# Max-pool graph layer followed by a top-two mixture-of-experts feed-forward

A Trainium2 kernel in raw Bass, and a series of changes to it. Each change is traced through the code, then its result is given.

The kernel runs as four blocks of hand-synchronised engine programs, and its node rows take up 25 tiles of 128 rows. The first block normalises and projects the node rows and stores them to `h_dram`; the second gathers one row per edge in 26 groups of 16 columns, keeps a running maximum in `run`, stores it to `run_dram`, and splits the expert weights into parts in the same loop. The third block adds the neighbour product, normalises again, and builds the expert queues as a sum of one-hot products in `ps[:, TQ, 0:QCOLS]`, with two turns of `oh_row` and `oh_col` slots. The fourth gathers queued tokens, runs the experts and adds the weighted rows into `out`. Counting semaphores order the engines; some start with a credit (`CREDIT`, `NG`, `G`) so that the first uses of a ring of buffers need no special case.

## The inputs

The reference program's inputs, by name, type and shape:

~~~text
x: float32 [3125, 256]
src: int32 [53125]
dst: int32 [53125]
edge_weight1: float32 [53125, 1]
L0_gnn_W_pool: float32 [256, 256]
L0_gnn_b_pool: float32 [256]
L0_gnn_W_self: float32 [256, 256]
L0_gnn_b_self: float32 [256]
L0_gnn_W_neigh: float32 [256, 256]
L0_gnn_b_neigh: float32 [256]
L0_ffn_Wg: float32 [256, 8]
L0_ffn_bg: float32 [8]
L0_ffn_W1: float32 [8, 256, 1024]
L0_ffn_b1: float32 [8, 1024]
L0_ffn_W2: float32 [8, 1024, 256]
L0_ffn_b2: float32 [8, 256]
~~~

## The kernel

This version passes the check below. Parts that the changes do not touch are left out, as marked.

~~~python
import concourse.bass as bass
from concourse import mybir
from contextlib import ExitStack
F32 = mybir.dt.float32
BF16 = mybir.dt.bfloat16
F16 = mybir.dt.float16
I32 = mybir.dt.int32
U32 = mybir.dt.uint32
ALU = mybir.AluOpType
ACT = mybir.ActivationFunctionType
AX = mybir.AxisListType
P = 128
N, D = 3125, 256
KD = D // P
NT = -(-N // P)
TAIL = N - (NT - 1) * P
E = 53125
COLS = 416
ETAIL = E - (P - 1) * COLS
G = 16
GROUPS = COLS // G
NEXP, HID = 8, 1024
KH = HID // P
CAP = NT * P
MOE_TILES = (2 * N + NEXP * (P - 1)) // P
QCOLS = NEXP * NT
XW = D + NEXP
SIGN = 2000
XSCALE = 1024.0
TOP = 13
EPS = 1e-5
NEG = -3.0e38
NOWHERE = 1.0e6
PAD_DST = 8191
NG = 4
PIECES = 8
RING = 4
TURNS = MOE_TILES // RING
CREDIT = 2
def gnn_moe(nc, x, src, dst, ew, Wp, bp, Ws, bs, Wn, bn, Wg, bg, W1, b1, W2, b2, out):
    ctx = ExitStack()
    with ctx:
        def sb(name, shape, dt=F32):
            return ctx.enter_context(nc.sbuf_tensor(name, shape, dt))
        def sem(name):
            return ctx.enter_context(nc.semaphore(name))
        def sems(name, n):
            return [sem(f"{name}{i}") for i in range(n)]
        h_dram = nc.dram_tensor("h_rows", (NT * P, D), F32).ap()
        run_dram = nc.dram_tensor("running_max", (P * COLS, D), F32).ap()
        x2_dram = nc.dram_tensor("ffn_in", (NT * P, XW), F32).ap()
        w2_split = nc.dram_tensor("w2_parts", (NEXP, P, 2 * KH * D), F16).ap()
# ... lines 53 to 55 left out
        ARENA = W2_AT + NEXP * KH * D
# ... lines 57 to 94 left out
        WCH = KD * HID
# ... lines 96 to 112 left out
        MIDDLE, LATE = 2, 1
# ... lines 114 to 177 left out
        end_f = sb("end_f", [P, NT])
        end_i = sb("end_i", [P, NT], I32)
        ei = sb("ei", [P, 2 * NG], I32)
        wm8 = sb("wm8", [P, PIECES])
        wm = sb("wm", [P, 2])
        wm1 = sb("wm1", [1, 2])
        sc1 = sb("sc1", [1, 2, 2])
        wsc = sb("wsc", [P, 2, 2])
        inv1 = sb("inv1", [P, NEXP])
        inv2 = sb("inv2", [P, NEXP])
        k1 = sb("k1", [P, NEXP])
        sh = sb("sh", [P, NEXP])
        k2 = sb("k2", [P, NEXP])
        code = sb("code", [P, NT])
        code_2 = sb("code_2", [P, 2, NT])
        distance = sb("distance", [P, 2, P], F16)
        bnd = sb("bnd", [P, 4, NEXP])
        q_tok = sb("q_tok", [P, QCOLS + MOE_TILES], I32)
        zrow = sb("zrow", [P, 32])
        tl = sb("tl", [1, 4, NEXP])
        tl_i = sb("tl_i", [1, NEXP], I32)
        tab_f = sb("tab_f", [1, 3, MOE_TILES])
        tab_e = sb("tab_e", [1, MOE_TILES + RING])
        pack_f = sb("pack_f", [1, TURNS])
        packs = sb("packs", [1, TURNS], I32)
        c_tab = sb("c_tab", [1, MOE_TILES], I32)
        ps = ctx.enter_context(nc.psum_tensor("ps", [P, 8, 512], F32))
        s_memx, s_eps, s_prep = sem("x_tail_zeroed"), sem("eps_set"), sem("edge_pads_set")
        s_const = sem("constants_made")
        s_memc = sem("constants_filled")
        s_st = sem("statistics_taken")
# ... lines 209 to 218 left out
        def linker(eng, base=None, s=s_dv, count=dv):
            def link(ins):
                count[0] += 1
                ins.then_inc(s, 1)
                eng.wait_ge(s, count[0] if base is None else base + count[0])
            return link
        s_past = sem("waits_passed")
        def settle(eng):
            eng.sem_inc(s_past, 1)
        def turns(eng, count):
            yield 0
            with eng.Fori(1, count) as it:
                yield it
        CHUNK = NT // 5
        FIRSTS = 2 * CHUNK
# ... lines 234 to 247 left out
        def flat(t):
            return t.rearrange("p t e -> p (t e)")
        def col(t, n):
            return t[:, bass.ds(n, 1)]
        def tile_of(t, n):
# ... lines 253 to 255 left out
        with nc.Block() as block:
            @block.sync
            def _(sp):
                def load(dst_ap, src_ap, s):
                    sp.dma_start(dst_ap, src_ap).then_inc(s, 16)
                for c in range(4):
                    load(xs[:, c * CHUNK:(c + 1) * CHUNK, 0:D], x_v[:, c * CHUNK:(c + 1) * CHUNK, :], s_x[c])
                sp.wait_ge(s_memx, 1)
                load(xs[:, 4 * CHUNK:NT - 1, 0:D], x_v[:, 4 * CHUNK:NT - 1, :], s_x[4])
                load(xs[0:TAIL, NT - 1, 0:D], x[(NT - 1) * P:N, :], s_x[4])
                sp.wait_ge(s_prep, 3)
                for t, a in ((src_i[:, 0:COLS], src.rearrange("(p c) -> p c", c=1)),
                             (dst_i, dst.rearrange("(p c) -> p c", c=1)), (w_e, ew)):
                    load(t[0:P - 1, :], a[0:(P - 1) * COLS, :].rearrange("(p c) o -> p (c o)", c=COLS), s_edge)
                    load(t[P - 1:P, 0:ETAIL], a[(P - 1) * COLS:E, :].rearrange("(p c) o -> p (c o)", c=ETAIL), s_edge)
                def store(n, q):
                    sp.wait_ge(s_hr, n + 1 + CREDIT)
                    sp.dma_start(tile_of(h_v, n), hr[:, q, :]).then_inc(s_hst[q], 16)
                with sp.Fori(0, NT // 2) as it:
                    for q in range(2):
                        store(it * 2 + q, q)
                store(NT - 1, 0)
                sp.wait_ge(s_hst[0], 16 * (NT // 2 + 1))
                sp.wait_ge(s_hst[1], 16 * (NT // 2))
                sp.wait_ge(s_edge, 16 * 6)
            @block.gpsimd
            def _(pool):
                pool.memset(src_i[:, :], 0).then_inc(s_prep, 1)
                pool.memset(dst_i[:, :], PAD_DST).then_inc(s_prep, 1)
                pool.memset(w_e[:, :], 0.0).then_inc(s_prep, 1)
                pool.memset(ident[:, :], 0.0).then_inc(s_memc, 1)
                pool.memset(ones[:, :], 1.0).then_inc(s_memc, 1)
                pool.memset(tri_lt[:, :], 1.0).then_inc(s_memc, 1)
                pool.memset(tri_le[:, :], 1.0).then_inc(s_memc, 1)
                pool.memset(valid[:, :], 1.0).then_inc(s_memc, 1)
                pool.wait_ge(s_memc, 5)
                pool.affine_select(out=ident[:, :], in_=ident[:, :], compare_op=ALU.not_equal, fill=1.0,
                                   base=0, pattern=[[-1, P]], channel_multiplier=1).then_inc(s_const, 1)
                pool.affine_select(out=tri_lt[:, :], in_=tri_lt[:, :], compare_op=ALU.is_gt, fill=0.0,
                                   base=0, pattern=[[1, P]], channel_multiplier=-1).then_inc(s_const, 1)
                pool.affine_select(out=tri_le[:, :], in_=tri_le[:, :], compare_op=ALU.is_ge, fill=0.0,
                                   base=0, pattern=[[1, P]], channel_multiplier=-1).then_inc(s_const, 1)
                pool.affine_select(out=valid[:, :], in_=valid[:, :], compare_op=ALU.is_ge, fill=0.0,
                                   base=N - 1, pattern=[[-P, NT]], channel_multiplier=-1).then_inc(s_const, 1)
                pool.iota(iota_r[:, :], [[1, P]], base=0, channel_multiplier=0,
                          allow_small_or_imprecise_dtypes=True).then_inc(s_const, 1)
                pool.iota(tok_f[:, :], [[P, NT]], base=0, channel_multiplier=1,
                          allow_small_or_imprecise_dtypes=True).then_inc(s_const, 1)
                pool.iota(pcol[:, :], [[0, 1]], base=-1, channel_multiplier=COLS,
                          allow_small_or_imprecise_dtypes=True).then_inc(s_const, 1)
            @block.vector
            def _(dve):
# ... lines 308 to 313 left out
                def stats(n):
                    dve.bn_stats(st[:, bass.ds(n, 1), :].rearrange("p a b -> p (a b)"), x_tile(n)).then_inc(s_st, 1)
                def statistics(a, b, turn):
                    dve.wait_ge(s_st, b)
                    moments(dve, link, a, b, s_var)
                    dve.wait_ge(s_std, turn)
                    dve.reciprocal(rstd[:, a:b], rstd[:, a:b]).then_inc(s_rstd, 1)
                    dve.wait_ge(s_rstd, turn)
                for c in range(2):
                    dve.wait_ge(s_x[c], 16)
# ... lines 324 to 326 left out
                def norm(n, q):
                    dve.wait_ge(s_tps, n - 1 + CREDIT)
                    dve.tensor_scalar(xn[:, q, :], x_tile(n), col(mean, n), col(rstd, n),
                                      ALU.subtract, ALU.mult).then_inc(s_xn, 1)
                def bias(n, q):
                    dve.wait_ge(s_y, n + 1 + CREDIT)
                    dve.wait_ge(s_hr, n - 1 + CREDIT)
# ... lines 334 to 353 left out
            def _(act):
# ... lines 355 to 367 left out
                def evac_weight(i):
                    act.wait_ge(s_wps, i + 1)
                    wT = (wpT, wsT, wnT[:, :, :])[i]
                    act.activation(wT.rearrange("p b o -> p (b o)"), ps[:, i, :], ACT.Copy).then_inc(s_wT, 1)
                def deviations(a, b, turn):
                    act.wait_ge(s_var, turn)
                    act.activation(rstd[:, a:b], var[:, a:b], ACT.Sqrt, bias=eps[:, 0:1]).then_inc(s_std, 1)
                act.wait_ge(s_eps, 2)
                act.activation(wm[:, 0:1], eps[:, 0:1], ACT.Sqrt)
# ... lines 377 to 383 left out
                def relu(it, n, q):
                    act.wait_ge(s_hs, n + 1 + CREDIT)
                    act.wait_ge(s_hst[q], 16 * it)
                    act.activation(hr[:, q, :], hs[:, q, :], ACT.Relu).then_inc(s_hr, 1)
                evac(0, 0)
                for it in turns(act, FIRSTS // 2 - 1):
# ... lines 390 to 401 left out
            def _(pe):
# ... lines 403 to 413 left out
                pe.wait_ge(s_wT, 1)
                def turn(n, q):
                    pe.wait_ge(s_xn, n + 1 + CREDIT)
                    pe.wait_ge(s_xT, n - 1 + CREDIT)
# ... lines 418 to 460 left out
        PIECE = WCH // PIECES
        INDEX_AT, HIGH_AT, BASE_AT = 1, 8, 11
        WLINKS = 4
        EXPONENT = 0xFF << 23
# ... lines 465 to 467 left out
        IOTA_H = iota_b[:, 0:32].unsqueeze(1).to_broadcast([P, G, 32])
        FIRST, LAST = 0, NEXP - 1
        BOTH, REST, NONE = 2, 1, 0
        def groups(eng, body):
            for it in turns(eng, NEXP):
                body(it, BOTH)
            body(NEXP, REST)
            with eng.Fori(NEXP + 1, GROUPS // 2) as it:
                body(it, NONE)
        def chunk_in_work(it, k, weights):
            if weights == BOTH:
                return not (it is FIRST and k == 0)
            return weights == REST and k == 0
        with nc.Block() as block:
            @block.sync
            def _(sp):
                def store_w2(it):
                    sp.wait_ge(s_wlo[1], it)
                    sp.dma_start(w2_split[bass.ds(it - 1, 1)].rearrange("e p k -> p (e k)"),
                                 w2st.rearrange("p a k -> p (a k)")).then_inc(s_w2s, 16)
                def load_weights(it, k):
                    sp.wait_ge(s_wlo[k], it)
                    w = (W1, W2)[k][bass.ds(it, 1)].rearrange("e (c p) h -> p (e c) h", p=P)
                    sp.dma_start(wst[:, k, :].rearrange("p (c h) -> p c h", c=(KD, KH)[k]), w)\
                      .then_inc(s_wld[k], 16)
                def body(it, weights):
                    for k in range(2):
                        g = it * 2 + k
                        for half in range(2):
                            sp.wait_ge(s_fold, g * G + G + (half + 1) * G // 2)
                            settle(sp)
                            if half == 1 and weights == BOTH and (k == 0 or it is not LAST):
                                load_weights(it + k, 1 - k)
                            sp.dma_start(run_v[:, bass.ds(g * G + half * G // 2, G // 2), :],
                                         run[:, k, half * G // 2:(half + 1) * G // 2, :]).then_inc(s_rst[k], 16)
                        if weights and k == 0 and it is not FIRST:
                            store_w2(it)
                load_weights(0, 0)
                for it in turns(sp, LAST):
                    body(it, BOTH)
                body(LAST, BOTH)
                body(NEXP, REST)
                with sp.Fori(NEXP + 1, GROUPS // 2) as it:
                    body(it, NONE)
                for k in range(2):
                    sp.wait_ge(s_rst[k], 32 * (GROUPS // 2))
                sp.wait_ge(s_w2s, 16 * NEXP)
            @block.gpsimd
            def _(pool):
                last_h, last_run = pool.to_reg(NT * P - 1), pool.to_reg(P * COLS - 1)
                pool.tensor_copy(idxg[:, 0, :], src_i[:, 0:G]).then_inc(s_idx, 1)
                with pool.Fori(0, GROUPS // 2) as it:
                    for k in range(2):
                        g = it * 2 + k
                        pool.wait_ge(s_idx, g + 1)
                        for s in range(G):
                            pool.wait_ge(s_scaled, g * G + s + 1)
                            settle(pool)
                            pool.indirect_dma_start(gath[:, s, :], None, h_dram,
                                                    bass.IndirectOffsetOnAxis(idxg[:, k, s:s + 1], 0),
                                                    bounds_check=last_h, oob_is_err=False)\
                                .then_inc(s_gat[s], 16)
                for k in range(2):
                    pool.wait_ge(s_rst[k], 32 * (GROUPS // 2))
                pool.wait_ge(s_fixi, 1)
                pool.indirect_dma_start(vrow[:, :], None, run_dram, bass.IndirectOffsetOnAxis(fix_i[:, 0:1], 0),
                                        bounds_check=last_run, oob_is_err=False).then_inc(s_v, 16)
                pool.wait_ge(s_cr, 1)
                pool.indirect_dma_start(run_dram, bass.IndirectOffsetOnAxis(fix_i[:, 0:1], 0), vfix[:, :], None,
                                        bounds_check=last_run, oob_is_err=False).then_inc(s_js, 16)
                pool.wait_ge(s_js, 16)
            @block.scalar
            def _(act):
                act.sem_inc(s_scaled, G)
                act.wait_ge(s_ep, 1)
                def high(e, k):
                    act.wait_ge(s_wsc, e * 2 + k + 1)
                    if k == 1:
                        act.wait_ge(s_w2s, e * 16)
                    part = w2st[:, 0, :] if k else w1_p[:, bass.ds(e, 1), 0, :].rearrange("p e k -> p (e k)")
                    act.activation(part, wst[:, k, :], ACT.Copy, scale=wsc[:, k, 0:1]).then_inc(s_whi[k], 1)
                def body(it, weights):
                    for k in range(2):
                        g = it * 2 + k
                        act.wait_ge(s_rst[k], it * 32)
                        act.wait_ge(s_fold, g * G + 1)
                        for s in range(G):
                            act.wait_ge(s_gat[s], g * 16 + 16)
                            act.activation(run[:, k, s, :], gath[:, s, :], ACT.Copy,
                                           scale=col(w_e, g * G + s)).then_inc(s_scaled, 1)
                            if s == 2:
                                act.wait_ge(s_btp, g + 1)
                                act.activation(xT[:, 0, :, :].rearrange("p c t -> p (c t)"), ps[:, 6, 0:D],
                                               ACT.Copy).then_inc(s_bxT, 1)
                            if s == HIGH_AT and chunk_in_work(it, k, weights):
                                high(it - 1 + k, 1 - k)
                groups(act, body)
                act.wait_ge(s_ct, 1)
                act.activation(stT.rearrange("p c t -> p (c t)"), ps[:, 0, 0:D], ACT.Copy).then_inc(s_cc, 1)
            @block.vector
            def _(dve):
# ... lines 569 to 633 left out
                def chunk_keep(it, k):
                    dve.wait_ge(s_wsb, it * 2 + k + 1)
                    dve.tensor_copy(wsc[:, k, :], ps[:, 7, 0:2]).then_inc(s_wsc, 1)
                    dve.tensor_copy(col((inv1, inv2)[k], it), ps[:, 7, 1:2]).then_inc(s_wsk, 1)
                def chunk_low(it, k, i):
                    if i == 0:
# ... lines 640 to 654 left out
                def chunk_before(it, k, s):
                    if s in (0, 1, 2, 5):
                        {0: chunk_floor, 1: chunk_exponent, 2: chunk_scale, 5: chunk_keep}[s](it, k)
                    elif s >= G - PIECES:
                        chunk_low(it, k, s - (G - PIECES))
                def body(it, weights):
                    for k in range(2):
                        g = it * 2 + k
                        dve.tensor_scalar(xn[:, 0, :], x_tile(g), col(mean, g), col(rstd, g),
                                          ALU.subtract, ALU.mult).then_inc(s_bxn, 1)
                        for s in range(G):
                            dve.wait_ge(s_scaled, g * G + s + 1 + G)
                            dve.wait_ge(s_fold, g * G + s + G)
                            before = run[:, k, s - 1, :] if s else run[:, 1 - k, G - 1, :]
                            dve.scalar_tensor_tensor(out=run[:, k, s, :], in0=before,
                                                     scalar=col(flag, g * G + s), in1=run[:, k, s, :],
                                                     op0=ALU.add, op1=ALU.max).then_inc(s_fold, 1)
                            if s == INDEX_AT:
                                dve.tensor_copy(idxg[:, 1 - k, :], src_i[:, bass.ds(g * G + G, G)])\
                                   .then_inc(s_idx, 1)
                            if s == 0:
                                dve.wait_ge(s_cnt, g)
                                hi = hi_f[:, bass.ds(g * G, G)].unsqueeze(2).to_broadcast([P, G, 32])
                                dve.tensor_tensor(oh_hi, hi, IOTA_H, ALU.is_equal)
                            last = dve.tensor_scalar(oh_lo[:, s, :], iota_b[:, :], col(lo_f, g * G + s), None,
                                                     ALU.is_equal)
                            if s == G - 1:
                                last.then_inc(s_oh, 1)
                            if weights == BOTH:
                                this_chunk(it, k, s)
                            if chunk_in_work(it, k, weights):
                                chunk_before(it - 1 + k, 1 - k, s)
                            if s == BASE_AT:
                                dve.wait_ge(s_by, g + 1)
                                dve.tensor_tensor(x_tile(g), x_tile(g), ps[:, 4, 0:D], ALU.add)\
                                   .then_inc(s_bx, 1)
# ... lines 691 to 730 left out
            def _(pe):
# ... lines 732 to 735 left out
                pe.matmul(ps[:, 1, 0:2 * P], ones[:, :], firstlast.rearrange("p a b -> p (a b)"),
                          start=True, stop=True).then_inc(s_flp, 1)
                pe.wait_ge(s_cb, 1)
                pe.matmul(ps[:, 2, 0:32], oh_lo[:, 0, :], oh_hi[:, 0, :], start=True, stop=False)\
                  .then_inc(s_cb, 1)
                def spread(e, k):
                    pe.wait_ge(s_wm1, (e * 2 + k) * 2 + 2)
                    pe.matmul(ps[:, 7, 0:2], ones[0:1, :], sc1[:, k, :], start=True, stop=True).then_inc(s_wsb, 1)
                def body(it, weights):
                    for k in range(2):
                        g = it * 2 + k
                        pe.wait_ge(s_bxn, g + 1)
                        for c in range(KD):
                            last = pe.transpose(ps[:, 6, c * P:(c + 1) * P], xn[:, 0, c * P:(c + 1) * P],
                                                ident[:, :])
                        last.then_inc(s_btp, 1)
                        pe.wait_ge(s_bxT, g + 1)
                        for c in range(KD):
                            pe.matmul(ps[:, 4, 0:D], xT[:, 0, c, :], wsT[:, c, :], start=(c == 0), stop=False)
                        pe.matmul(ps[:, 4, 0:D], ones[0:1, :], bsn_b[0:1, 0, :], start=False, stop=True)\
                          .then_inc(s_by, 1)
                        if chunk_in_work(it, k, weights):
                            spread(it - 1 + k, 1 - k)
                        if weights == BOTH:
                            pe.wait_ge(s_wmx, g + 1)
                            pe.matmul(ps[0:1, 5, 0:P], wm[:, k:k + 1], ident[:, :], start=True, stop=True)\
                              .then_inc(s_wmt, 1)
                        pe.wait_ge(s_oh, g + 1)
                        for s in range(G):
                            last = pe.matmul(ps[:, 2, 0:32], oh_lo[:, s, :], oh_hi[:, s, :],
                                             start=False, stop=False)
                        last.then_inc(s_cnt, 1)
                groups(pe, body)
                pe.wait_ge(s_cnt, GROUPS)
                pe.wait_ge(s_bx, GROUPS)
                pe.matmul(ps[:, 2, 0:32], ones[:, :], zrow[:, :], start=False, stop=True).then_inc(s_dgr, 1)
                pe.wait_ge(s_dg, 3)
                pe.matmul(ps[:, 3, 0:NT], tri_le[:, :], deg[:, :], start=True, stop=True)
                pe.matmul(ps[:, 3, 64:64 + NT], ones[:, :], deg[:, :], start=True, stop=True).then_inc(s_dsum, 1)
                pe.wait_ge(s_fold, COLS + G)
                for c in range(KD):
                    last = pe.transpose(ps[:, 0, c * P:(c + 1) * P], run[:, 1, G - 1, c * P:(c + 1) * P],
                                        ident[:, :])
                last.then_inc(s_ct, 1)
                pe.wait_ge(s_cs, 1)
                for c in range(KD):
                    last = pe.transpose(ps[:, 1, c * P:(c + 1) * P], stT[:, c, :], ident[:, :])
                last.then_inc(s_ct, 1)
        s_ei, s_ng = sem("end_index_ready"), sems("neigh_gathered", NG)
        s_ngm, s_ntp, s_nT = sem("neigh_masked"), sem("neigh_transposed"), sem("neighT_ready")
        s_ny, s_x1, s_x1s = sem("neigh_product"), sem("x1_ready"), sem("x1_stored")
        s_nst, s_var2, s_std2 = sem("statistics2_taken"), sem("variances2_ready"), sem("deviations2_ready")
        s_x2, s_x2k = sem("x2_ready"), sem("x2_kept")
        s_x2p, s_x2T, s_x2s = sem("x2_transposed"), sem("x2T_ready"), sem("x2_stored")
        s_gu = sem("gate_product")
        s_r = sem("routing_vector_chain")
        s_dif, s_th, s_wd = sem("top2_difference"), sem("tanh_ready"), sem("dense_weights_ready")
        s_mem, s_rk = sem("members_ready"), sem("ranks_ready")
        s_hf, s_ds, s_or = sem("slot_halves_ready"), sem("distances_ready"), sem("row_one_hots_ready")
        s_z, s_oq, s_qm, s_qd = (sem("queue_constants_ready"), sem("queue_one_hots_ready"), sem("queue_product"),
                                 sem("queues_complete"))
        s_w = sem("expert_inputs_loaded")
        qr = [0]
        out_v = out[0:(NT - 1) * P, :].rearrange("(t p) d -> p t d", p=P)
        b1_s = arena[:, B1_AT:B2_AT].rearrange("p (e h) -> p e h", e=NEXP)
        b2_s = arena[:, B2_AT:W2_AT].rearrange("p (e d) -> p e d", e=NEXP)
        w2_p = arena[:, W2_AT:ARENA].bitcast(F16).rearrange("p (e k) -> p e k", e=NEXP)
        EARLY = NEXP - MIDDLE - LATE
        TG, TR, TT, TQ = 2, 3, 1, 0
        with nc.Block() as block:
            @block.sync
            def _(sp):
                def store_x1(n):
                    sp.wait_ge(s_x1, n + 1 + CREDIT)
                    sp.dma_start(tile_of(out_v, n), x_tile(n)).then_inc(s_x1s, 16)
                def load(d, a, s):
                    sp.dma_start(d, a).then_inc(s, 16)
                with sp.Fori(0, NT - 1) as n:
                    store_x1(n)
                sp.wait_ge(s_x1, NT + CREDIT)
                sp.dma_start(out[(NT - 1) * P:N, :], xs[0:TAIL, NT - 1, 0:D]).then_inc(s_x1s, 16)
                load(b1_s.rearrange("p e h -> p (e h)"), b1.rearrange("e h -> (e h)").partition_broadcast(P), s_w)
                load(b2_s.rearrange("p e h -> p (e h)"), b2.rearrange("e h -> (e h)").partition_broadcast(P), s_w)
                load(w2_p[:, 0:EARLY], w2_split[0:EARLY].rearrange("e p k -> p e k"), s_w)
                sp.wait_ge(s_x2k, NT + NG)
                sp.wait_ge(s_wd, 1)
                sp.dma_start(x2_v, xs[:, 0:NT, :]).then_inc(s_x2s, 16)
                sp.wait_ge(s_hf, 1)
                load(w2_p[:, EARLY:NEXP - LATE], w2_split[EARLY:NEXP - LATE].rearrange("e p k -> p e k"), s_w)
                sp.wait_ge(s_w, 64)
                sp.wait_ge(s_x2s, 16)
            @block.gpsimd
            def _(pool):
                last_row = pool.to_reg(P * COLS - 1)
                pool.memset(zeros_q, 0.0).then_inc(s_z, 1)
                def indices(n, half, count):
                    pool.wait_ge(s_ngm, n + 1)
                    settle(pool)
                    pool.tensor_copy(ei[:, half * NG:half * NG + count], end_i[:, bass.ds(n, count)])\
                        .then_inc(s_ei, 1)
                def neigh(n, u):
                    pool.wait_ge(s_ngm, n + 1)
                    settle(pool)
                    pool.indirect_dma_start(ng[:, u % NG, :], None, run_dram,
                                            bass.IndirectOffsetOnAxis(ei[:, u:u + 1], 0),
                                            bounds_check=last_row, oob_is_err=False).then_inc(s_ng[u % NG], 16)
                with pool.Fori(0, NT // (2 * NG)) as it:
                    for half in range(2):
                        n = it * 2 * NG + half * NG
                        indices(n, half, NG)
                        pool.wait_ge(s_ei, it * 2 + half + 1)
                        settle(pool)
                        for u in range(NG):
                            neigh(n + u, half * NG + u)
                indices(NT - 1, 0, 1)
                pool.wait_ge(s_ei, NT // NG + 1)
                neigh(NT - 1, 0)
                pool.iota(iota_q, [[1, QCOLS]], base=0, channel_multiplier=0,
                          allow_small_or_imprecise_dtypes=True).then_inc(s_z, 1)
            @block.scalar
            def _(act):
                act.sem_inc(s_ngm, NG)
                act.sem_inc(s_nT, CREDIT)
                act.sem_inc(s_x2T, NG)
                act.sem_inc(s_x2k, NG)
                def mask(it, n, u):
                    act.wait_ge(s_ng[u], it * 16 + 16)
                    act.wait_ge(s_ntp, n - 1 + CREDIT)
                    act.activation(ngm[:, u % 2, :], ng[:, u, :], ACT.Copy, scale=col(dmask, n)).then_inc(s_ngm, 1)
                def evac_n(n, q):
                    act.wait_ge(s_ntp, n + 1 + CREDIT)
                    act.wait_ge(s_ny, n - 1 + CREDIT)
                    act.activation(xT[:, q, :, :].rearrange("p c t -> p (c t)"), ps[:, 6 + q, 0:D],
                                   ACT.Copy).then_inc(s_nT, 1)
                mask(0, 0, 0)
                with act.Fori(0, NT // NG) as it:
                    for u in range(NG):
                        n = it * NG + u
                        mask(it + (u + 1) // NG, n + 1, (u + 1) % NG)
                        evac_n(n, u % 2)
                evac_n(NT - 1, 0)
                act.wait_ge(s_var2, 1)
                act.activation(rstd[:, 0:NT], var[:, 0:NT], ACT.Sqrt, bias=eps[:, 0:1]).then_inc(s_std2, 1)
                def evac_x2(n, u):
                    act.wait_ge(s_x2p, n + 1)
                    act.wait_ge(s_gu, n - 1 + CREDIT)
                    act.activation(xT[:, u % 2, :, :].rearrange("p c t -> p (c t)"), ps[:, 4 + u, 0:D],
                                   ACT.Copy).then_inc(s_x2T, 1)
                    act.activation(x_tile(n), x2_ring[:, u, :], ACT.Copy).then_inc(s_x2k, 1)
                act.wait_ge(s_x1s, 16 * NT)
                with act.Fori(0, NT // NG) as it:
                    for u in range(NG):
                        evac_x2(it * NG + u, u)
                evac_x2(NT - 1, 0)
                act.wait_ge(s_dif, 1)
                act.activation(th, diff, ACT.Tanh, scale=0.5).then_inc(s_th, 1)
                def row_one_hot(n, turn):
                    act.activation(distance[:, turn, :], iota_q[:, 0:P], ACT.Abs, scale=-1.0,
                                   bias=col(half_f[:, 0, 1], n)).then_inc(s_ds, 1)
                    act.wait_ge(s_ds, n + 1)
                    act.activation(oh_row[:, turn * 2 + 1, :], distance[:, turn, :], ACT.Relu, scale=-1.0,
                                   bias=ones[:, 0:1]).then_inc(s_or, 1)
                act.wait_ge(s_hf, 1)
                act.wait_ge(s_z, 2)
                for it in turns(act, NT // 2):
                    for q in range(2):
                        if it is not FIRST:
                            act.wait_ge(s_qm, it * 2 + q - 1)
                        settle(act)
                        row_one_hot(it * 2 + q, q)
                act.wait_ge(s_qm, NT - 2)
                row_one_hot(NT - 1, 0)
            @block.vector
            def _(dve):
                dve.sem_inc(s_x1, CREDIT)
                def add(n, q):
                    dve.wait_ge(s_ny, n + 1 + CREDIT)
                    dve.tensor_tensor(x_tile(n), x_tile(n), ps[:, 4 + q, 0:D], ALU.add).then_inc(s_x1, 1)
                    dve.wait_ge(s_x1, n + 1 + CREDIT)
                    dve.bn_stats(st[:, bass.ds(n, 1), :].rearrange("p a b -> p (a b)"), x_tile(n))\
                       .then_inc(s_nst, 1)
                with dve.Fori(0, NT // 2) as it:
                    for q in range(2):
                        add(it * 2 + q, q)
                add(NT - 1, 0)
                dve.wait_ge(s_nst, NT)
                link = linker(dve, s=s_r, count=qr)
# ... lines 923 to 925 left out
                def norm(n, u):
                    dve.wait_ge(s_x2k, n + 1)
                    dve.tensor_scalar(x2_ring[:, u, :], x_tile(n), col(mean, n), col(rstd, n),
                                      ALU.subtract, ALU.mult).then_inc(s_x2, 1)
                dve.wait_ge(s_ngm, NT + NG)
# ... lines 931 to 976 left out
                                              op1=ALU.add))
                for c in range(2):
                    last = dve.tensor_tensor(prod[:, c], oh[:, c], pos, ALU.mult)
                link(last)
                for c in range(2):
                    last = dve.tensor_reduce(slot_f[:, c, :], prod[:, c], AX.X, ALU.add)
                link(last)
                link(dve.tensor_tensor(slot_f, slot_f, nowhere.unsqueeze(1).to_broadcast([P, 2, NT]), ALU.add))
                link(dve.tensor_copy(slot_i, slot_f))
                dve.tensor_scalar(half_i[:, 0], slot_i, P - 1, None, ALU.bitwise_and)
                link(dve.tensor_scalar(half_i[:, 1], slot_i, 7, None, ALU.arith_shift_right))
                dve.tensor_copy(half_f, half_i).then_inc(s_hf, 1)
                dve.wait_ge(s_hf, 1)
                dve.wait_ge(s_z, 2)
                def one_hots(n, turn):
                    dve.tensor_scalar(oh_row[:, turn * 2, :], iota_q[:, 0:P], col(half_f[:, 0, 0], n), None,
                                      ALU.is_equal)
                    for c in range(2):
                        dve.tensor_scalar(oh_col[:, turn * 2 + c, :], iota_q[:, :], col(half_f[:, 1, c], n),
                                          col(code, n), ALU.is_equal, ALU.mult).then_inc(s_oq, 1)
                for it in turns(dve, NT // 2):
                    for q in range(2):
                        if it is not FIRST:
                            dve.wait_ge(s_qm, it * 2 + q - 1)
                        one_hots(it * 2 + q, q)
                dve.wait_ge(s_qm, NT - 2)
                one_hots(NT - 1, 0)
                link(dve.tensor_scalar(tl[:, 0, :], cum[0:1, :, NT - 1], float(P - 1), None, ALU.add))
                link(dve.tensor_copy(tl_i[:, :], tl[:, 0, :]))
                link(dve.tensor_scalar(tl_i[:, :], tl_i[:, :], 7, None, ALU.arith_shift_right))
                link(dve.tensor_copy(tl[:, 1, :], tl_i[:, :]))
                link(dve.memset(tl[:, 3, :], 0.0))
                link(dve.tensor_tensor_scan(tl[:, 2, :], tl[:, 1, :], tl[:, 3, :], 0.0, ALU.add, ALU.add))
                shape = [1, MOE_TILES, NEXP - 1]
# ... lines 1011 to 1039 left out
            def _(pe):
                for s in (s_ntp, s_ny, s_gu):
                    pe.sem_inc(s, CREDIT)
                def turn(n, q):
                    pe.wait_ge(s_ngm, n + 1 + NG)
                    pe.wait_ge(s_nT, n - 1 + CREDIT)
# ... lines 1046 to 1076 left out
                turn2(0, 0)
                with pe.Fori(0, NT // NG) as it:
                    for u in range(NG):
                        turn2(it * NG + u + 1, (u + 1) % NG)
                        gate(it * NG + u, u)
                gate(NT - 1, 0)
                pe.wait_ge(s_z, 1)
                pe.matmul(ps[:, TQ, 0:QCOLS], zeros_q[:, 0:P], zeros_q, start=True, stop=False)
                pe.wait_ge(s_mem, 1)
                pe.matmul(ps[:, TR, 0:QCOLS], tri_lt[:, :], flat(member), start=True, stop=True)
                pe.matmul(ps[:, TT, 0:QCOLS], ones[:, :], flat(member), start=True, stop=True).then_inc(s_rk, 1)
                def put(n, turn):
                    for c in range(2):
                        b = turn * 2 + c
                        pe.wait_ge(s_oq, n * 2 + c + 1)
                        if c == 1:
                            pe.wait_ge(s_or, n + 1)
                        last = pe.matmul(ps[:, TQ, 0:QCOLS], oh_row[:, b, :], oh_col[:, b, :],
                                         start=False, stop=False)
                    last.then_inc(s_qm, 1)
                with pe.Fori(0, NT // 2) as it:
                    for q in range(2):
                        put(it * 2 + q, q)
                put(NT - 1, 0)
                pe.wait_ge(s_z, 1)
                pe.matmul(ps[:, TQ, 0:QCOLS], zeros_q[:, 0:P], zeros_q, start=False, stop=True).then_inc(s_qd, 1)
        s_tok = sem("tokens_ready")
        s_xg, s_tok0 = sems("tokens_gathered", RING), sem("token_buffers_cleared")
        s_xp, s_xh, s_xe = sem("tokens_transposed"), sem("tokensT_high"), sem("tokensT_ready")
        s_hp, s_pre, s_gel = sem("hidden_product"), sem("hidden_biased"), sem("hidden_ready")
        s_gp, s_hh, s_hl = sem("hidden_transposed"), sem("hiddenT_high"), sem("hiddenT_ready")
        s_w2 = sem("last_w2_loaded")
# ... lines 1109 to 1136 left out
        XP, HP, GP, YP = (0, 7), 1, 3, 5
        HALF = KH // 2
        with nc.Block() as block:
            @block.gpsimd
            def _(pool):
                last_tok = pool.to_reg(N - 1)
                pool.memset(tg[:, :, :], 0.0).then_inc(s_tok0, 1)
                pool.wait_ge(s_tok0, 1)
                def gather(it, n, u):
                    c = pool.value_load(c_tab[0:1, bass.ds(n, 1)], min_val=0, max_val=QCOLS + MOE_TILES - 1)
                    pool.tensor_copy(toks[:, u, 0:1], col(q_tok, c)).then_inc(s_tok, 1)
                    pool.wait_ge(s_tok, n + 1)
                    settle(pool)
                    pool.indirect_dma_start(tg[:, u, :], None, x2_dram,
                                            bass.IndirectOffsetOnAxis(toks[:, u, 0:1], 0),
                                            bounds_check=last_tok, oob_is_err=False).then_inc(s_xg[u], 16)
                def add_rows(it, n, u):
                    pool.wait_ge(s_add[1 - u % 2], it * 32 + (u + 1) // 2 * 16)
                    pool.wait_ge(s_xg[u], it * 16 + 16)
                    settle(pool)
                    pool.tensor_copy(back[:, u % 2, 0:1], toks[:, u, 0:1]).then_inc(s_back, 1)
                    pool.wait_ge(s_back, n + 1)
                    pool.wait_ge(s_yw, n + 1 + CREDIT)
                    settle(pool)
                    pool.indirect_dma_start(out, bass.IndirectOffsetOnAxis(back[:, u % 2, 0:1], 0),
                                            yw[:, u % 2, :], None, bounds_check=last_tok, oob_is_err=False,
                                            compute_op=ALU.add).then_inc(s_add[u % 2], 16)
                for u in range(RING):
                    gather(0, u, u)
                for it in turns(pool, TURNS - 1):
                    for u in range(RING):
                        add_rows(it, it * RING + u, u)
                        gather(it + 1, it * RING + u + RING, u)
                for u in range(RING):
                    add_rows(TURNS - 1, MOE_TILES - RING + u, u)
                for q in range(2):
                    pool.wait_ge(s_add[q], MOE_TILES // 2 * 16)
            def pipeline(eng, tokens, between, hidden, output):
                def turn(it, last=False):
                    pack = eng.value_load(packs[0:1, bass.ds(it, 1)], min_val=0, max_val=NEXP ** (RING + 1) - 1)
                    e = [(pack >> (3 * j)) & (NEXP - 1) for j in range(RING + 1)]
# ... lines 1178 to 1191 left out
            def _(act):
# ... lines 1193 to 1197 left out
                def high_x(it, n, u):
                    act.wait_ge(s_xp, n + 1 + RING)
                    act.wait_ge(s_hp, 2 * (n - 1 + CREDIT))
                    act.activation(tgT[:, u % 2, 0].rearrange("p c t -> p (c t)"), ps[:, XP[u % 2], 0:D], ACT.Copy,
                                   scale=XSCALE).then_inc(s_xh, 1)
                def gelu(n, q, e):
                    for half in range(2):
# ... lines 1205 to 1209 left out
                def high_h(n, e):
                    for half in range(2):
# ... lines 1212 to 1215 left out
                        act.activation(hidT[:, 0, half * HALF:half * HALF + HALF, :].rearrange("p c t -> p (c t)"),
                                       ps[:, GP + half, :], ACT.Copy, scale=col(sh, e)).then_inc(s_hh, 1)
                def weigh(it, n, u, e):
                    act.wait_ge(s_yb, n + 1)
                    act.wait_ge(s_add[u % 2], it * 32 + u // 2 * 16)
                    settle(act)
                    act.activation(yw[:, u % 2, :], yb[:, u % 2, :], ACT.Copy,
                                   scale=col(tg[:, u], D + e)).then_inc(s_yw, 1)
                high_x(0, 0, 0)
                high_x(0, 1, 1)
# ... lines 1226 to 1262 left out
            def _(pe):
# ... lines 1264 to 1272 left out
                PASSES = ((0, 0), (0, 1), (1, 0))
# ... lines 1274 to 1308 left out
_INS = ['x', 'src', 'dst', 'edge_weight1', 'L0_gnn_W_pool', 'L0_gnn_b_pool', 'L0_gnn_W_self', 'L0_gnn_b_self',
        'L0_gnn_W_neigh', 'L0_gnn_b_neigh', 'L0_ffn_Wg', 'L0_ffn_bg', 'L0_ffn_W1', 'L0_ffn_b1', 'L0_ffn_W2',
        'L0_ffn_b2']
def kernel(**inputs):
# ... lines 1313 to 1318 left out
    for name in _INS:
        a = _np.ascontiguousarray(inputs[name])
        arrays[f"in_{name}_dram"] = a
        args.append(nc.dram_tensor(f"in_{name}_dram", a.shape, _mybir.dt.from_np(a.dtype), kind="ExternalInput").ap())
    args.append(nc.dram_tensor("out_dram", (N, D), F32, kind="ExternalOutput").ap())
# ... lines 1324 to 1327 left out
~~~

## The check

Each version is built for the chip and then run in the instruction-level simulator with its race detector on. The run must end, and the outputs must be finite and agree with the reference within bounds. A version can fail by a data race (a PSUM bank conflict among them), a semaphore race, a deadlock, NaN or inf, wrong values, a read of memory that it has not written, or a refusal by the build. The simulator fills memory that was never written with NaN and refuses most reads of bytes that still belong to an earlier tile.

## Change 1, to the kernel above

~~~diff
--- before.py
+++ after.py
@@ -889,22 +889,6 @@
                 evac_x2(NT - 1, 0)
                 act.wait_ge(s_dif, 1)
                 act.activation(th, diff, ACT.Tanh, scale=0.5).then_inc(s_th, 1)
-                def row_one_hot(n, turn):
-                    act.activation(distance[:, turn, :], iota_q[:, 0:P], ACT.Abs, scale=-1.0,
-                                   bias=col(half_f[:, 0, 1], n)).then_inc(s_ds, 1)
-                    act.wait_ge(s_ds, n + 1)
-                    act.activation(oh_row[:, turn * 2 + 1, :], distance[:, turn, :], ACT.Relu, scale=-1.0,
-                                   bias=ones[:, 0:1]).then_inc(s_or, 1)
-                act.wait_ge(s_hf, 1)
-                act.wait_ge(s_z, 2)
-                for it in turns(act, NT // 2):
-                    for q in range(2):
-                        if it is not FIRST:
-                            act.wait_ge(s_qm, it * 2 + q - 1)
-                        settle(act)
-                        row_one_hot(it * 2 + q, q)
-                act.wait_ge(s_qm, NT - 2)
-                row_one_hot(NT - 1, 0)
             @block.vector
             def _(dve):
                 dve.sem_inc(s_x1, CREDIT)
@@ -989,10 +973,11 @@
                 dve.wait_ge(s_hf, 1)
                 dve.wait_ge(s_z, 2)
                 def one_hots(n, turn):
-                    dve.tensor_scalar(oh_row[:, turn * 2, :], iota_q[:, 0:P], col(half_f[:, 0, 0], n), None,
-                                      ALU.is_equal)
                     for c in range(2):
-                        dve.tensor_scalar(oh_col[:, turn * 2 + c, :], iota_q[:, :], col(half_f[:, 1, c], n),
+                        b = turn * 2 + c
+                        dve.tensor_scalar(oh_row[:, b, :], iota_q[:, 0:P], col(half_f[:, 0, c], n), None,
+                                          ALU.is_equal)
+                        dve.tensor_scalar(oh_col[:, b, :], iota_q[:, :], col(half_f[:, 1, c], n),
                                           col(code, n), ALU.is_equal, ALU.mult).then_inc(s_oq, 1)
                 for it in turns(dve, NT // 2):
                     for q in range(2):
@@ -1089,8 +1074,6 @@
                     for c in range(2):
                         b = turn * 2 + c
                         pe.wait_ge(s_oq, n * 2 + c + 1)
-                        if c == 1:
-                            pe.wait_ge(s_or, n + 1)
                         last = pe.matmul(ps[:, TQ, 0:QCOLS], oh_row[:, b, :], oh_col[:, b, :],
                                          start=False, stop=False)
                     last.then_inc(s_qm, 1)
~~~

The second row one-hot of each tile moves from the scalar engine's Abs and Relu pair to an `ALU.is_equal` on the vector engine, and the tensor engine's wait on `s_or` goes. Two things are to be checked: whether each `oh_row` slot is fully written once `s_oq` reaches the count `put` awaits, and whether `s_qm` shows a slot's earlier product finished before `one_hots` rewrites it.

In `one_hots(n, turn)` an `ALU.is_equal` without an increment writes `oh_row[:, b, :]`, and the `oh_col` instruction directly behind it carries `then_inc(s_oq, 1)`. That makes two increments per tile, and `put` waits for `n * 2 + c + 1`, the one behind slot `b`. The Trainium skill's PSUM page states that VectorE's queue is strict FIFO, and the passing kernel already publishes slot `turn * 2` under the first `oh_col`'s increment. Both slots are therefore whole when the matmul reads them. Their inputs are ready too, after `s_hf` at 1 and `s_z` at 2.

`put` increments `s_qm` on its `c == 1` matmul. The same page has matmuls complete in program order, so a count of m means both products of tiles 0 to m - 1 are finished. Tile n reuses the slots of tile n - 2 and waits for `it * 2 + q - 1`, which is n - 1 and includes that tile. Tiles 0 and 1 are the loop's first users of their slots. Tile 24 waits for `NT - 2` = 23, which includes tile 22.

Verdict: it passes the check.

Result: the version passed the check.

## Change 2, to the kernel above

~~~diff
--- before.py
+++ after.py
@@ -190,7 +190,7 @@
         k2 = sb("k2", [P, NEXP])
         code = sb("code", [P, NT])
         code_2 = sb("code_2", [P, 2, NT])
-        distance = sb("distance", [P, 2, P], F16)
+        distance = sb("distance", [P, NG, P], F16)
         bnd = sb("bnd", [P, 4, NEXP])
         q_tok = sb("q_tok", [P, QCOLS + MOE_TILES], I32)
         zrow = sb("zrow", [P, 32])
@@ -857,6 +857,7 @@
                 act.sem_inc(s_ngm, NG)
                 act.sem_inc(s_nT, CREDIT)
                 act.sem_inc(s_x2T, NG)
+                act.sem_inc(s_or, NG)
                 act.sem_inc(s_x2k, NG)
                 def mask(it, n, u):
                     act.wait_ge(s_ng[u], it * 16 + 16)
@@ -889,20 +890,26 @@
                 evac_x2(NT - 1, 0)
                 act.wait_ge(s_dif, 1)
                 act.activation(th, diff, ACT.Tanh, scale=0.5).then_inc(s_th, 1)
-                def row_one_hot(n, turn):
-                    act.activation(distance[:, turn, :], iota_q[:, 0:P], ACT.Abs, scale=-1.0,
+                def distances(n, u):
+                    act.activation(distance[:, u, :], iota_q[:, 0:P], ACT.Abs, scale=-1.0,
                                    bias=col(half_f[:, 0, 1], n)).then_inc(s_ds, 1)
+                def row_one_hot(n, u):
                     act.wait_ge(s_ds, n + 1)
-                    act.activation(oh_row[:, turn * 2 + 1, :], distance[:, turn, :], ACT.Relu, scale=-1.0,
+                    act.activation(oh_row[:, u % 2 * 2 + 1, :], distance[:, u, :], ACT.Relu, scale=-1.0,
                                    bias=ones[:, 0:1]).then_inc(s_or, 1)
                 act.wait_ge(s_hf, 1)
                 act.wait_ge(s_z, 2)
-                for it in turns(act, NT // 2):
-                    for q in range(2):
-                        if it is not FIRST:
-                            act.wait_ge(s_qm, it * 2 + q - 1)
+                distances(0, 0)
+                for it in turns(act, NT // NG):
+                    for u in range(NG):
+                        n = it * NG + u
+                        act.wait_ge(s_or, n + 2)
                         settle(act)
-                        row_one_hot(it * 2 + q, q)
+                        distances(n + 1, (u + 1) % NG)
+                        if it is not FIRST or u > 1:
+                            act.wait_ge(s_qm, n - 1)
+                            settle(act)
+                        row_one_hot(n, u)
                 act.wait_ge(s_qm, NT - 2)
                 row_one_hot(NT - 1, 0)
             @block.vector
@@ -1090,7 +1097,7 @@
                         b = turn * 2 + c
                         pe.wait_ge(s_oq, n * 2 + c + 1)
                         if c == 1:
-                            pe.wait_ge(s_or, n + 1)
+                            pe.wait_ge(s_or, n + 1 + NG)
                         last = pe.matmul(ps[:, TQ, 0:QCOLS], oh_row[:, b, :], oh_col[:, b, :],
                                          start=False, stop=False)
                     last.then_inc(s_qm, 1)
~~~

The buffer `distance` grows to `NG` slots, each Abs is issued one tile ahead of its Relu, and `s_or` starts at `NG`. Two things are to be checked: whether `act.wait_ge(s_or, n + 2)` covers the Relu that last read the slot `distances(n + 1, (u + 1) % NG)` writes, and whether `put` and the `s_qm` waits still protect each `oh_row` slot's fill and reuse.

`distances(n + 1, (u + 1) % NG)` fills slot (n + 1) mod 4, last read by the Relu of tile n - 3. `s_or` starts at 4 and gains one per Relu, all from ScalarE, whose queue the Trainium skill's PSUM page calls strict FIFO. `s_or` at n + 2 therefore means n - 2 Relus are finished, tiles 0 to n - 3, which includes that reader. For n up to 2 the credit alone meets the wait, and those slots are new. At any n the Relus of tiles 0 to n - 1 are already issued, enough for a count of n + 4, so the wait can always be met.

`put(n)` now waits for n + 1 + 4, which is the credit plus the Relus of tiles 0 to n, so its row slot is filled. `NG` is even, so `u % 2 * 2 + 1` is the slot `turn * 2 + 1` that `put` reads. From n = 2 on, `act.wait_ge(s_qm, n - 1)` shows the product of tile n - 2, the slot's earlier user, finished. Tile 24 finds its Abs in slot 0 and waits for 23, which includes tile 22.

Verdict: it passes the check.

Result: the version passed the check.

## Change 3, to the kernel above

~~~diff
--- before.py
+++ after.py
@@ -889,19 +889,22 @@
                 evac_x2(NT - 1, 0)
                 act.wait_ge(s_dif, 1)
                 act.activation(th, diff, ACT.Tanh, scale=0.5).then_inc(s_th, 1)
-                def row_one_hot(n, turn):
+                def distances(n, turn):
                     act.activation(distance[:, turn, :], iota_q[:, 0:P], ACT.Abs, scale=-1.0,
                                    bias=col(half_f[:, 0, 1], n)).then_inc(s_ds, 1)
+                def row_one_hot(n, turn):
                     act.wait_ge(s_ds, n + 1)
                     act.activation(oh_row[:, turn * 2 + 1, :], distance[:, turn, :], ACT.Relu, scale=-1.0,
                                    bias=ones[:, 0:1]).then_inc(s_or, 1)
                 act.wait_ge(s_hf, 1)
                 act.wait_ge(s_z, 2)
+                distances(0, 0)
                 for it in turns(act, NT // 2):
                     for q in range(2):
+                        distances(it * 2 + q + 1, 1 - q)
                         if it is not FIRST:
                             act.wait_ge(s_qm, it * 2 + q - 1)
-                        settle(act)
+                            settle(act)
                         row_one_hot(it * 2 + q, q)
                 act.wait_ge(s_qm, NT - 2)
                 row_one_hot(NT - 1, 0)
~~~

The Abs is split into `distances`, issued one tile ahead of its Relu over the same two slots, and `settle` runs only after an `s_qm` wait. Two things are to be checked: whether `s_ds` at `n + 1` shows that tile `n`'s own Abs has landed, and whether the Relu that last read a `distance` slot is known to be finished before `distances` writes that slot again.

Before the Relu of tile n is issued, the scalar engine has issued the Abs of tiles 0 to n + 1 (0 to 24 for the last tile), each with one increment of `s_ds`. All come from one engine whose queue the Trainium skill's PSUM page calls strict FIFO, so increment n + 1 is that of tile n's own Abs. `act.wait_ge(s_ds, n + 1)` holds.

`distance` still has two slots, so `distances(n + 1, 1 - q)` writes the slot that the Relu of tile n - 1 reads. Follow the first pass, `it` = 0. The queue gets Abs 0 into slot 0, Abs 1 into slot 1, then Relu 0, which waits for `s_ds` at 1 and reads slot 0. At q = 1 the next instruction is Abs 2 into slot 0. No wait stands between: the `s_qm` wait comes after the Abs and is skipped in this pass anyway, and the scalar engine does not await `s_or`, Relu 0's only increment.

The skill's ScalarE page says that back-to-back ACTIVATEs overlap by about 93 ns, so queue order does not show Relu 0 finished. The Abs overwrites slot 0 with its reader unaccounted for, a race on `distance`.

Verdict: it fails with a data race.

Result: the version failed with a data race.

~~~text
RaceCondition: Single-core race (core 0)
WRITE(distance) without proper synchronization with prior op READ(distance) which is Activation instruction #629, but this WRITE is only synchronized with Activation instructions through #627.
Prior Instruction I-4240 : ACT Activation wait:S[distances_ready]>=1 out=[dt.float16@arena_set+84616:[[86016, 128], [1, 128]]] in=[dt.float16@distance_set:[[256, 128], [1, 128]], dt.float32@ones_set:[[128, 128], [1, 1]], -1, 0] func=ActivationFunctionType.Relu  update:S[row_one_hots_ready]++1
Current Instruction I-4241 : ACT Activation out=[dt.float16@distance_set:[[256, 128], [1, 128]]] in=[dt.float16@arena_set+81920:[[86016, 128], [1, 128]], dt.float32@arena_set+41387:[[43008, 128], [1, 1]], -1, 0] func=ActivationFunctionType.Abs  update:S[distances_ready]++1
~~~
